# Decoder layer: self-attention, cross-attention and sorted mixture of experts

A Trainium2 kernel in Tile, and a series of changes to it. Each change is traced through the code, then its result is given.

The kernel runs self-attention for two batches of 1024 tokens, then cross-attention to a 77-token context, then a shared expert and a top-two choice among eight experts. The attention part is laid out under `tc.manual_schedule`, which fixes the order on the named engines, while the framework derives all waits from the tiles that are read and written. For the experts, the 4096 token-expert pairs are sorted into `NTE` = 23 tiles of 256 slots, each owned by one expert. The expert loop fetches weights and gathered rows two tiles ahead, runs `first_layer` for tile i and `second_layer` for tile i - 1, and scatters the products into `pairs`. Its buffers rotate through tags: three slots for `w1`, `w2` and `xg`, two for `xgT`, `hT` and `y`; at the end `pairs` is added into `acc`.

## The inputs

The reference program's inputs, by name, type and shape:

~~~text
x: float32 [2, 1024, 256]
ctx_1024: float32 [2, 77, 256]
mask_BxSxS2_ik1: int32 [2, 1024, 77]
L0_attn_Wq: float32 [256, 256]
L0_attn_Wk: float32 [256, 256]
L0_attn_Wv: float32 [256, 256]
L0_attn_rel_table: float32 [511, 16]
L0_attn_gamma: float32 [256]
L0_attn_beta: float32 [256]
L0_xattn_Wq: float32 [16, 256, 16]
L0_xattn_Wk: float32 [16, 256, 16]
L0_xattn_Wv: float32 [16, 256, 16]
L0_xattn_Wu: float32 [256, 256]
L0_xattn_bu: float32 [256]
L0_ffn_W1: float32 [8, 256, 1024]
L0_ffn_b1: float32 [8, 1024]
L0_ffn_W2: float32 [8, 1024, 256]
L0_ffn_b2: float32 [8, 256]
L0_ffn_gate_W: float32 [256, 8]
L0_ffn_shared_W: float32 [256, 256]
L0_ffn_shared_b: float32 [256]
L0_ffn_gamma: float32 [256]
L0_ffn_beta: float32 [256]
~~~

## The kernel

This version passes the check below. Parts that the changes do not touch are left out, as marked.

~~~python
from contextlib import ExitStack
import concourse.bass as bass
import concourse.tile as tile
from concourse import mybir
from concourse.masks import make_identity
from concourse._compat import with_exitstack
F32 = mybir.dt.float32
I32 = mybir.dt.int32
AF = mybir.ActivationFunctionType
ALU = mybir.AluOpType
AX = mybir.AxisListType
P = 128
B = 2
S = 1024
D = 256
H = 16
DH = 16
N = B * S
NT = N // P
QT = S // P
NG = 4
T2 = 77
E = 8
HID = 1024
NH = HID // P
LAG = 10
TS = 256
NTE = (2 * N + E * (TS - 1)) // TS
NS = NTE * TS // P
FLAT = 510
M_TAB = 1016
@with_exitstack
def decoder_kernel(
    ctx: ExitStack,
    tc: tile.TileContext,
    x: bass.AP,
    context: bass.AP,
    mask: bass.AP,
    a_wq: bass.AP,
# ... lines 40 to 59 left out
):
    nc = tc.nc
    const = ctx.enter_context(tc.tile_pool(name="const", bufs=1))
    small = ctx.enter_context(tc.tile_pool(name="small", bufs=4))
    work = ctx.enter_context(tc.tile_pool(name="work", bufs=2))
    psum = ExitStack()
    ctx.enter_context(psum)
    def banks(name, bufs):
        return psum.enter_context(tc.tile_pool(name=name, bufs=bufs, space=bass.MemoryType.PSUM))
    ring = banks("ring", 8)
    def one(name):
        return ring.tile([P, 512], F32, tag="one", name=name)
    flip = [0]
    def evacuate(dst, src):
        flip[0] ^= 1
        if flip[0]:
            nc.vector.tensor_copy(dst, src)
        else:
            nc.scalar.copy(dst, src)
    dram = ctx.enter_context(tc.tile_pool(name="dram", bufs=1, space=bass.MemoryType.DRAM))
    xnd = dram.tile([N, D], F32, name="xnd")
    pairs = dram.tile([2 * N, D], F32, name="pairs")
    xs = const.tile([P, NT, D], F32, name="xs")
    xf = x.rearrange("b s d -> (b s) d")
    outf = out.rearrange("b s d -> (b s) d")
    def load_x(c):
        nc.sync.dma_start(
            out=xs[:, 4 * c : 4 * c + 4, :],
            in_=xf[512 * c : 512 * c + 512, :].rearrange("(t p) d -> p t d", p=P),
        )
    def load_rows(src, name, cols, pool=const):
        t = pool.tile([P, 2, cols], F32, name=name)
        nc.scalar.dma_start(out=t, in_=src.rearrange("(kc p) f -> p kc f", p=P))
        return t
    def load_bcast(src, name):
        t = const.tile([P, D], F32, name=name)
        nc.sync.dma_start(out=t, in_=src.rearrange("(o d) -> o d", o=1).to_broadcast([P, D]))
        return t
    def load_heads(src, name, pool, eng):
        t = pool.tile([P, 2, H, DH], F32, name=name)
        for kc in range(2):
            eng.dma_start(
                out=t[:, kc, :, :], in_=src[:, kc * P : (kc + 1) * P, :].rearrange("h p k -> p h k")
            )
        return t.rearrange("p kc h k -> p kc (h k)")
    ident = const.tile([P, P], F32, name="ident")
    nhalf = const.tile([P, NT], F32, name="nhalf")
    xnT = const.tile([P, 2, N], F32, name="xnT")
    keep = ExitStack()
    kp = keep.enter_context(tc.tile_pool(name="keep", bufs=1))
    bias_o = kp.tile([P, B, QT, D], F32, name="bias_o")
    att = ExitStack()
    at1 = att.enter_context(tc.tile_pool(name="at1", bufs=1))
    at2 = att.enter_context(tc.tile_pool(name="at2", bufs=2))
    first = ExitStack()
    fst = first.enter_context(tc.tile_pool(name="fst", bufs=1))
    def norm_scale(mv, n, eps):
        r = small.tile([P, NT], F32, tag="rstd", name="rstd")
        nc.vector.tensor_scalar(r[:, :n], mv[:, :, 1], eps, None, ALU.add)
        nc.gpsimd.tensor_tensor(r[:, :n], r[:, :n], nhalf[:, :n], ALU.pow)
        return r
    def stats(src, n):
        st = small.tile([P, NT, 6], F32, tag="bnst", name="bnst")
        mv = small.tile([P, NT, 2], F32, tag="bnmv", name="bnmv")
        for t in range(n):
            nc.vector.bn_stats(st[:, t, :], src[:, t, :])
            nc.vector.bn_aggr(mv[:, t, :], st[:, t, :])
        return mv[:, :n, :]
    def scales(c, live=None):
        mv = stats(xs[:, 4 * c : 4 * c + 4, :], 4)
        r = norm_scale(mv, 4, 1e-5)
        if live is not None:
            nc.vector.tensor_tensor(r[:, :4], r[:, :4], live, ALU.mult)
        return mv, r
    def scaled(c, mv, r):
        xn = work.tile([P, 4, D], F32, tag="xn", name="xn")
        for t in range(4):
            nc.vector.tensor_scalar(
                xn[:, t, :],
                xs[:, 4 * c + t, :],
                mv[:, t, 0:1],
                r[:, t : t + 1],
                ALU.subtract,
                ALU.mult,
            )
        return xn
    def normalized(c, live=None):
        return scaled(c, *scales(c, live))
    def transposed(xn, dst):
        pt = big("pxT")
        for kc in range(2):
            for t in range(4):
                nc.tensor.transpose(
                    pt[:, kc, t * P : (t + 1) * P], xn[:, t, kc * P : (kc + 1) * P], ident
                )
        evacuate(dst, pt)
    def add_rows(c, row):
        src = xs[:, 4 * c : 4 * c + 4, :]
        nc.gpsimd.tensor_tensor(src, src, row.unsqueeze(1).to_broadcast([P, 4, D]), ALU.add)
    def affine_residual(o, dst, c, gamma, eps):
        mv = stats(o, 4)
        r = norm_scale(mv, 4, eps)
        for t in range(4):
            nc.vector.scalar_tensor_tensor(
                o[:, t, :], o[:, t, :], mv[:, t, 0:1], gamma, ALU.subtract, ALU.mult
            )
        for t in range(4):
            nc.vector.scalar_tensor_tensor(
                dst[:, t, :], o[:, t, :], r[:, t : t + 1], xs[:, 4 * c + t, :], ALU.mult, ALU.add
            )
    tab = at1.tile([P, M_TAB], F32, name="tab")
    flat_of = at1.tile([P, 1], F32, name="flat_of")
    vaug = at1.tile([P, QT, H, 32, B], F32, name="vaug")
    own, extra, use = (
        [const.tile([P, 1], F32, name=f"{n}{i}") for i in range(2)] for n in ("own", "extra", "use")
    )
    shifts = [at1.tile([P, 4, NG, 32], F32, name=f"shift{i}") for i in range(2)]
    vx = const.tile([P, B, H, 2, DH], F32, name="vx")
    hsel = const.tile([P, 4], F32, name="hsel")
    wqk, raws = {}, {}
    ordered = tc.manual_schedule(
        engines={nc.tensor.engine, nc.vector.engine, nc.scalar.engine, nc.gpsimd.engine}
    )
    ordered.__enter__()
    make_identity(nc, ident)
    nc.gpsimd.memset(nhalf, -0.5)
    load_x(0)
    for name, src in (("wk", a_wk), ("wq", a_wq)):
        raws[name] = load_rows(src, f"{name}raw", D, fst)
    load_x(1)
    cx = fst.tile([P, B, D], F32, name="cx")
# ... lines 191 to 199 left out
    mk = fst.tile([P, NT, T2], I32, name="mk")
    nc.sync.dma_start(out=mk, in_=mask.rearrange("b (t p) k -> p (b t) k", p=P))
    beta_a = load_bcast(a_beta, "beta_a")
    nc.vector.memset(vaug[:, : QT // 2], 0.0)
    nc.gpsimd.memset(vaug[:, QT // 2 :], 0.0)
    nc.gpsimd.memset(vaug.rearrange("p k h r b -> p (k h) r b")[:, :, DH, :], 1.0)
    i32 = ident.rearrange("p (g r) -> p g r", r=32)
    for i in range(2):
        nc.vector.tensor_reduce(own[i], i32[:, :, DH * i : DH * i + DH], AX.XY, ALU.add)
        nc.vector.tensor_reduce(extra[i], i32[:, :, DH * (1 - i)], AX.X, ALU.add)
        nc.vector.tensor_tensor(use[i], own[i], extra[i], ALU.add)
    nc.vector.tensor_reduce(
        hsel, ident.rearrange("p (a j r) -> p j a r", a=2, j=4), AX.XY, ALU.add
    )
    nc.vector.tensor_scalar(hsel, hsel, 0.25, None, ALU.mult)
    for name, raw in raws.items():
        w = at1.tile([P, 2, 2, 4, 2, DH], F32, name=f"{name}2")
        for G in range(2):
            for kc in range(2):
                nc.scalar.copy(
                    w[:, kc, G],
                    raw[:, kc, P * G : P * G + P].rearrange("p (i h d) -> p h i d", i=2, h=4),
                )
        wqk[name] = w.rearrange("p kc g h i d -> p kc (g h i d)")
    def rest_of_loads():
        nc.vector.tensor_copy(tab[:, FLAT - 7 :], flat_of.to_broadcast([P, M_TAB - FLAT + 7]))
        for a in range(8):
            nc.sync.dma_start(
                out=tab[16 * a : 16 * a + 16, : FLAT + 1 - a], in_=a_relT[:, a : FLAT + 1]
            )
        for m in shifts:
            nc.gpsimd.memset(m, 0.0)
        nc.gpsimd.memset(vx, 0.0)
    gamma_a = load_bcast(a_gamma, "gamma_a")
    bu = load_bcast(c_bu, "bu")
    fgw = const.tile([P, 2, E], F32, name="fgw")
    nc.sync.dma_start(out=fgw, in_=f_gate.rearrange("(kc p) f -> p kc f", p=P))
    cwq = load_heads(c_wq, "cwq", const, nc.sync)
    cwu = const.tile([P, 2, D], F32, name="cwu")
    nc.sync.dma_start(out=cwu, in_=c_wu.rearrange("(kc p) f -> p kc f", p=P))
    tokens = {}
    def measure_tokens(c):
        tokens[c] = scales(c)
    def scale_tokens(c):
        tokens[c] = scaled(c, *tokens[c])
    def turn_tokens(c):
        xn = tokens.pop(c)
        for kc in range(2):
            pt = one("pxT")
            for t in range(4):
                nc.tensor.transpose(
                    pt[:, t * P : (t + 1) * P], xn[:, t, kc * P : (kc + 1) * P], ident
                )
            dst = xnT[:, kc, 512 * c : 512 * c + 512]
            if kc == 0 and c < 2:
                nc.vector.tensor_copy(dst, pt)
            else:
                nc.scalar.copy(dst, pt)
    def values(c, u):
        b, k0 = c // 2, 4 * (c % 2) + 2 * u
        pv = one("pv").rearrange("p (t f) -> p t f", f=D)
        for t in range(2):
            tt = 4 * c + 2 * u + t
            for kc in range(2):
# ... lines 264 to 269 left out
                )
        nc.scalar.copy(
            vaug[:, k0 : k0 + 2, :, 0:DH, b], pv.rearrange("p t (h d) -> p t h d", h=H)
        )
    vsum = at1.tile([P, H, DH, B], F32, name="vsum")
    def add_values():
        nc.gpsimd.tensor_tensor(vsum, vaug[:, 0, :, 0:DH, :], vaug[:, 1, :, 0:DH, :], ALU.add)
        for kt in range(2, QT):
            nc.gpsimd.tensor_tensor(vsum, vsum, vaug[:, kt, :, 0:DH, :], ALU.add)
    def flat_bias():
        pf = one("pflat")
# ... lines 281 to 286 left out
        )
        pf = pf.rearrange("p (h d b) -> p h d b", b=B, d=DH)
        for g in range(NG):
            if 960 - 64 * (4 * g + 3) >= FLAT:
                for b in range(B):
                    nc.scalar.copy(
                        bias_o[:, b, :, 64 * g : 64 * g + 64].rearrange(
                            "p t (h d) -> p t h d", h=4
                        ),
                        pf[:, 4 * g : 4 * g + 4, :, b].unsqueeze(1).to_broadcast([P, QT, 4, DH]),
                    )
    bTs = {}
    def bias_half(g, half):
        if half == 0:
            bTs[g] = at1.tile([P, S], F32, tag="bT", name=f"bT{g}")
# ... lines 302 to 304 left out
        for kt in range(QT):
            for hh in range(4):
                h = 4 * g + hh
                m0 = FLAT if flat else 8 * kt + 960 - 64 * h + 512 * half
                nc.tensor.matmul(
                    pb[32 * hh : 32 * hh + 32, : 1 if flat else 512],
                    lhsT=vaug[:, kt, h, 0:DH, :].rearrange("p d b -> p (d b)"),
                    rhs=tab[:, m0 : m0 + (1 if flat else 512)],
                    start=(kt == 0),
                    stop=(kt == QT - 1),
                )
        src = (
            pb[:, 0:1].unsqueeze(2).to_broadcast([P, 64, 8])
            if flat
            else pb.rearrange("p (m r) -> p r m", r=64)[:, ::-1, :]
        )
        nc.scalar.copy(bq[:, :, 8 * half : 8 * half + 8], src)
    def bias_turn(g, u):
        pbt = one("pbt").rearrange("p (t f) -> p t f", f=P)
        for t in range(4):
            nc.tensor.transpose(
                pbt[:, t, :], bTs[g][:, (4 * u + t) * P : (4 * u + t + 1) * P], ident
            )
        pbt = pbt.rearrange("p t (h d b) -> p t h d b", h=4, b=B)
        for b in range(B):
            nc.scalar.copy(
                bias_o[:, b, 4 * u : 4 * u + 4, 64 * g : 64 * g + 64].rearrange(
                    "p t (h d) -> p t h d", h=4
                ),
                pbt[:, :, :, :, b],
            )
    mb = const.tile([P, NT, T2], F32, name="mb")
    live = const.tile([P, NT], F32, name="live")
    cxT = fst.tile([P, 2, B, T2], F32, name="cxT")
    kbd = const.tile([P, 2, B, 4, T2], F32, name="kbd")
    def context_turn():
        pc = one("pc").rearrange("p (kc f) -> p kc f", kc=2)
        for kc in range(2):
            for b in range(B):
                nc.tensor.transpose(
                    pc[:, kc, b * T2 : (b + 1) * T2],
                    cx[:T2, b, kc * P : (kc + 1) * P],
                    ident[:T2, :T2],
                )
        nc.scalar.copy(cxT.rearrange("p kc b t -> p kc (b t)"), pc[:, :, : B * T2])
    def context_keys(G):
        pk = one("pk")
# ... lines 352 to 359 left out
        for j in range(4):
            nc.scalar.mul(
                kbd[:, G, :, j, :],
                pk[:, : B * T2].rearrange("p (b t) -> p b t", b=B),
                hsel[:, j : j + 1],
            )
    def context_values(b):
# ... lines 367 to 375 left out
        for i in range(2):
            nc.scalar.copy(
                vx[:T2, b, i::2, i, :],
                pv[:T2, :D].rearrange("p (h i d) -> p i h d", i=2, d=DH)[:, i, :, :],
            )
    def mask_bias():
        nc.vector.tensor_scalar(mb, mk, 0, -1000000000.0, ALU.is_equal, ALU.mult)
        nc.vector.tensor_reduce(live, mb, AX.X, ALU.max)
        nc.vector.tensor_scalar(live, live, 0.0, None, ALU.is_ge)
    halves = [(b, g, qb) for b in range(B) for g in range(NG) for qb in range(2)]
    units = {}
    outs = {}
    def project(w, name, j):
# ... lines 389 to 399 left out
        if name == "wq":
            if j == 0:
                units[w, "q"] = at2.tile([P, S], F32, tag="qc", name=f"qc{w}")
            nc.scalar.copy(units[w, "q"][:, cols], pp)
            return
        for i in range(2):
            if j == 0:
                units[w, "k", i] = at2.tile([P, S], F32, tag=f"kT{i}", name=f"kT{i}_{w}")
            nc.vector.tensor_scalar(
                units[w, "k", i][:, cols], pp, own[i][:, 0:1], extra[i][:, 0:1], ALU.mult, ALU.add
            )
    pieces = [("wk", 0), ("wq", 0), ("wk", 1), ("wq", 1)]
    largest = {}
    def stream_a(n, hh):
        h, r = n // 8, n % 8
        b, g, qb = halves[h]
        if h not in largest:
            largest[h] = at2.tile([P, 4, 4, 2], F32, tag="mx", name=f"mx{h}", bufs=3)
# ... lines 418 to 431 left out
    def shift_queries(h):
# ... lines 433 to 438 left out
        qh = at2.tile([P, 512], F32, tag="qB", name=f"qB{h}")
# ... lines 440 to 454 left out
    def stream_b(m, hh):
# ... lines 456 to 466 left out
        powers[m, hh] = atp.tile([P, 512], F32, tag="pt", name="pt")
        nc.scalar.activation(powers[m, hh], s, AF.Exp, scale=1.0 / 16.0)
    sums = {}
    def times_v(m):
# ... lines 471 to 481 left out
        if kt == 0:
            sums[h] = atp.tile([P, 512], F32, tag="avs", name=f"avs{h}", bufs=2)
            nc.scalar.copy(sums[h], av)
            return
        part = atp.tile([P, 512], F32, tag="part", name=f"part{m}", bufs=3)
        nc.scalar.copy(part, av)
        nc.gpsimd.tensor_tensor(sums[h], sums[h], part, ALU.add)
    def collect(h):
        b, g, qb = halves[h]
        if (b, qb) not in outs:
            outs[b, qb] = kp.tile([P, 4, D], F32, tag="o", name=f"o{b}{qb}", bufs=2)
        o, avs = outs[b, qb], sums.pop(h)
        rs = small.tile([P, 4, 4], F32, tag="rs", name="rs")
# ... lines 495 to 549 left out
    for n in range(steps + LAG + 4):
# ... lines 551 to 554 left out
        if n == 9:
            first.close()
            atp = att.enter_context(tc.tile_pool(name="atp", bufs=12))
# ... lines 558 to 574 left out
    def big(name):
        return ps2.tile([P, 2, 512], F32, tag="big", name=name)
    def one(name):
        return ps1.tile([P, 512], F32, tag="one", name=name)
    logits = const.tile([P, NT, E], F32, name="logits")
    with tc.tile_pool(name="cr2", bufs=2) as cr2:
        qxs, probs, PTs = {}, {}, {}
        def queries(c):
# ... lines 583 to 585 left out
            qxs[c] = cr2.tile([P, 2, 512], F32, tag="qx", name=f"qx{c}")
# ... lines 587 to 597 left out
        def scores(i):
            c, t = i // 4, i % 4
            b = c // 2
            st = cr2.tile([P, H, T2], F32, tag="st", name=f"st{i}", bufs=4)
# ... lines 602 to 618 left out
            cm = small.tile([P, H], F32, tag="cm", name="cm")
# ... lines 620 to 624 left out
            cs = small.tile([P, H], F32, tag="cs", name="cs")
# ... lines 626 to 629 left out
        def turn(i):
            c, t = i // 4, i % 4
            if t == 0:
                PTs[c] = cr2.tile([P, H, 512], F32, tag="PT", name=f"PT{c}")
            st = probs.pop(i)
            for G in range(2):
                pp = big("ppT").rearrange("p a (h f) -> p (a h) f", f=P)
                for h in range(8):
                    nc.tensor.transpose(pp[:T2, h, :], st[:, 8 * G + h, :], ident)
                nc.scalar.copy(
                    PTs[c][:T2, 8 * G : 8 * G + 8, P * t : P * t + P], pp[:T2, :, :]
                )
        def attend(c):
            b = c // 2
            PT = PTs.pop(c)
            oT = cr2.tile([P, 2, 512], F32, tag="oT", name=f"oT{c}")
            for G in range(2):
                po = one("pco")
                for i in range(2):
                    for r in range(4):
                        h = 8 * G + 2 * r + i
                        nc.tensor.matmul(
                            po[32 * r : 32 * r + 32, :],
                            lhsT=vx[:T2, b, h, :, :].rearrange("p i d -> p (i d)"),
                            rhs=PT[:T2, h, :],
                            start=(i == 0),
                            stop=(i == 1),
                        )
                nc.scalar.copy(oT[:, G, :], po)
            for u in range(2):
                pu = one("pu").rearrange("p (t f) -> p t f", f=D)
# ... lines 661 to 671 left out
        def gate(c):
            xn = normalized(c)
            nc.sync.dma_start(
                out=xnd[512 * c : 512 * c + 512, :].rearrange("(t p) d -> p t d", p=P), in_=xn
            )
            transposed(xn, xnT[:, :, 512 * c : 512 * c + 512])
            pg = one("pg")
            for t in range(4):
                for kc in range(2):
                    nc.tensor.matmul(
                        pg[:, E * t : E * t + E],
                        lhsT=xnT[:, kc, (4 * c + t) * P : (4 * c + t + 1) * P],
                        rhs=fgw[:, kc, :],
                        start=(kc == 0),
                        stop=(kc == 1),
                    )
            nc.vector.tensor_copy(
                logits[:, 4 * c : 4 * c + 4, :],
                pg[:, : 4 * E].rearrange("p (t e) -> p t e", e=E),
            )
        with tc.manual_schedule(engines={nc.tensor.engine}):
            queries(0)
            for i in range(NT + 7):
                if i < NT:
                    scores(i)
                if 0 <= i - 2 < NT:
                    turn(i - 2)
                if i % 4 == 1 and i + 3 < NT:
                    queries(i // 4 + 1)
                if i % 4 == 3 and i > 3:
                    attend(i // 4 - 1)
                if i % 4 == 2 and i > 6:
                    gate(i // 4 - 2)
    keep.close()
    wmoe = ctx.enter_context(tc.tile_pool(name="wmoe", bufs=3))
    with tc.tile_pool(name="ff1", bufs=1) as ff1, ExitStack() as later:
        srt = ExitStack()
        fs = srt.enter_context(tc.tile_pool(name="fs", bufs=1))
        fsw = load_rows(f_sw, "fsw", D)
        fsb = load_bcast(f_sb, "fsb")
        gamma_f = load_bcast(f_gamma, "gamma_f")
        beta_f = load_bcast(f_beta, "beta_f")
        for c in range(4):
            add_rows(c, beta_f)
        b2 = ff1.tile([E, D], F32, name="b2")
        nc.scalar.dma_start(out=b2, in_=f_b2)
        b1 = ff1.tile([E * NH, P], F32, name="b1")
        nc.scalar.dma_start(out=b1, in_=f_b1.rearrange("e (hc p) -> (e hc) p", p=P))
        b1T = ff1.tile([P, E * NH], F32, name="b1T")
        pb1 = one("pb1")
        nc.tensor.transpose(pb1[:, : E * NH], b1, ident[: E * NH, : E * NH])
        nc.vector.tensor_copy(b1T, pb1[:, : E * NH])
        rank = ff1.tile([P, E], F32, name="rank")
        for e in range(E):
            nc.gpsimd.memset(rank[:, e : e + 1], float(E - e))
        def counted(name, pattern, base, mult, shape):
            i = ff1.tile(shape, I32, name=f"{name}_i")
            nc.gpsimd.iota(i, pattern=pattern, base=base, channel_multiplier=mult)
            f = ff1.tile(shape, F32, name=name)
            nc.gpsimd.tensor_copy(f, i)
            return f
        iota_p = counted("iota_p", [[1, P]], 0, 0, [P, P])
        iota_e = counted("iota_e", [[1, E]], 0, 0, [P, E])
        thresh = counted("thresh", [[TS, E]], 0, 0, [P, E])
        pair_no = counted("pair_no", [[N, 2], [P, NT]], 1, 1, [P, 2, NT])
        ones = ff1.tile([P, P], F32, name="ones")
        nc.gpsimd.memset(ones, 1.0)
        before = ff1.tile([P, P], F32, name="before")
        nc.gpsimd.affine_select(
            out=before, in_=ones, compare_op=ALU.is_gt, fill=0.0, base=0,
            pattern=[[1, P]], channel_multiplier=-1,
        )
        shape = [P, NT, E]
        def gt(name):
            return ff1.tile(shape, F32, name=name)
        def g1(name):
            return ff1.tile([P, NT], F32, name=name)
        def over(v):
            return v.unsqueeze(2).to_broadcast(shape)
        pr, cand = gt("pr"), gt("cand")
        lm = g1("lm")
        nc.vector.tensor_reduce(lm, logits, AX.X, ALU.max)
        nc.vector.tensor_tensor(pr, logits, over(lm), ALU.subtract)
        nc.scalar.activation(pr, pr, AF.Exp)
        nc.vector.tensor_reduce(lm, pr, AX.X, ALU.add)
        nc.vector.reciprocal(lm, lm)
        nc.vector.tensor_tensor(pr, pr, over(lm), ALU.mult)
        hots = ff1.tile([P, 2, NT, E], F32, name="hots")
        tops = ff1.tile([P, 2, NT], F32, name="tops")
        for i in range(2):
            best, hot = g1(f"best{i}"), hots[:, i, :, :]
            nc.vector.tensor_reduce(tops[:, i, :], pr, AX.X, ALU.max)
            nc.vector.tensor_tensor(cand, pr, over(tops[:, i, :]), ALU.is_equal)
            nc.vector.tensor_tensor(
                cand, cand, rank.unsqueeze(1).to_broadcast(shape), ALU.mult
            )
            nc.vector.tensor_reduce(best, cand, AX.X, ALU.max)
            nc.vector.tensor_tensor(hot, cand, over(best), ALU.is_equal)
            if i == 0:
                nc.vector.tensor_scalar(cand, hot, 2.0, None, ALU.mult)
                nc.vector.tensor_tensor(pr, pr, cand, ALU.subtract)
        acca = ff1.tile([P, NT + 9, E], F32, name="acca")
        accb = ff1.tile([P, NT + 9, E], F32, name="accb")
        nc.gpsimd.memset(acca, 0.0)
        nc.gpsimd.memset(accb, 0.0)
        taken = ff1.tile(shape, F32, name="taken")
# ... lines 778 to 786 left out
        total = ff1.tile([P, E], F32, name="total")
# ... lines 788 to 794 left out
        fill8 = ff1.tile([P, E, E], F32, name="fill8")
# ... lines 796 to 801 left out
        nta = ff1.tile([P, 4 + E], F32, name="nta")
        ntb = ff1.tile([P, 4 + E], F32, name="ntb")
        ntile = ff1.tile([P, E], F32, name="ntile")
# ... lines 805 to 813 left out
        first = ff1.tile([P, E], F32, name="first")
# ... lines 815 to 818 left out
        sel = ff1.tile([P, 2, NT, E], F32, name="sel")
# ... lines 820 to 822 left out
        slot = ff1.tile([P, 2, NT], F32, name="slot")
        nc.vector.tensor_reduce(slot, sel, AX.X, ALU.add)
        slot_i = ff1.tile([P, 2, NT], I32, name="slot_i")
        part_i = ff1.tile([P, 2, 2, NT], I32, name="part_i")
        part = ff1.tile([P, 2, 2, NT], F32, name="part")
# ... lines 828 to 833 left out
        nc.vector.tensor_tensor(
            tops, tops, lm.unsqueeze(1).to_broadcast([P, 2, NT]), ALU.mult
        )
        hi_hot = fs.tile([P, 2 * NT, NS], F32, name="hi_hot")
        given = fs.tile([P, 2 * NT, 2, NS], F32, name="given")
        lo_hot = fs.tile([P, 2 * NT, P], F32, name="lo_hot")
# ... lines 840 to 845 left out
        )
        nc.gpsimd.tensor_tensor(
            given[:, :, 0, :],
            hi_hot,
            pair_no.rearrange("p c t -> p (c t)").unsqueeze(2).to_broadcast(flat),
            ALU.mult,
        )
        nc.vector.tensor_tensor(
            given[:, :, 1, :],
            hi_hot,
            tops.rearrange("p c t -> p (c t)").unsqueeze(2).to_broadcast(flat),
            ALU.mult,
        )
        for q in range(4):
# ... lines 860 to 877 left out
        pair = ff1.tile([P, NS], F32, name="pair")
        nc.vector.tensor_scalar(
            pair, pinv[:, :NS], 0.0, float(2 * N + 1), ALU.is_equal, ALU.mult
        )
        nc.vector.scalar_tensor_tensor(
            pair, pair, -1.0, pinv[:, :NS], ALU.add, ALU.add
        )
        to_row = ff1.tile([P, NS], I32, name="to_row")
        from_row = ff1.tile([P, NS], I32, name="from_row")
        nc.vector.tensor_copy(to_row, pair)
        nc.vector.tensor_scalar(from_row, to_row, N - 1, None, ALU.bitwise_and)
        by = ff1.tile([P, NS], F32, name="by")
        nc.vector.tensor_copy(by, pinv[:, NS : 2 * NS])
        past = fs.tile([P, NTE, E], F32, name="past")
        nc.vector.tensor_tensor(
            past,
            ends.unsqueeze(1).to_broadcast([P, NTE, E]),
            iota_p[:, :NTE].unsqueeze(2).to_broadcast([P, NTE, E]),
            ALU.is_le,
        )
        owner = ff1.tile([P, NTE], F32, name="owner")
        nc.vector.tensor_reduce(owner, past, AX.X, ALU.add)
        nc.vector.tensor_scalar(owner, owner, float(E - 1), None, ALU.min)
        owner_i = ff1.tile([P, NTE], I32, name="owner_i")
        nc.vector.tensor_copy(owner_i, owner)
        nc.vector.tensor_tensor(
            past,
            owner.unsqueeze(2).to_broadcast([P, NTE, E]),
            iota_e.unsqueeze(1).to_broadcast([P, NTE, E]),
            ALU.is_equal,
        )
        b1x = fs.tile([P, NTE, NH, E], F32, name="b1x")
        nc.vector.tensor_tensor(
            b1x,
            past.unsqueeze(2).to_broadcast([P, NTE, NH, E]),
            b1T.rearrange("p (e h) -> p h e", e=E).unsqueeze(1).to_broadcast([P, NTE, NH, E]),
            ALU.mult,
        )
        b1s = ff1.tile([P, NTE, NH], F32, name="b1s")
        nc.vector.tensor_reduce(b1s, b1x, AX.X, ALU.add)
        comb = gt("comb")
        nc.vector.tensor_tensor(
            sel, hots, tops.unsqueeze(3).to_broadcast([P, 2, NT, E]), ALU.mult
        )
        nc.vector.tensor_tensor(comb, sel[:, 0], sel[:, 1], ALU.add)
        acc = ff1.tile([P, NT, D], F32, name="acc")
        def shared(c):
            psh = big("psh").rearrange("p a (t f) -> p (a t) f", f=D)
            for t in range(4):
                tt = 4 * c + t
                for kc in range(2):
                    nc.tensor.matmul(
                        psh[:, t, :],
                        lhsT=xnT[:, kc, tt * P : (tt + 1) * P],
                        rhs=fsw[:, kc, :],
                        start=(kc == 0),
                        stop=(kc == 1),
                    )
            a4 = acc[:, 4 * c : 4 * c + 4, :]
            nc.vector.tensor_tensor(
                a4, psh, fsb.unsqueeze(1).to_broadcast([P, 4, D]), ALU.add
            )
            nc.scalar.activation(a4, a4, AF.Gelu)
        def biases(c):
            a4 = acc[:, 4 * c : 4 * c + 4, :]
            pct = one("pct").rearrange("p (t f) -> p t f", f=P)
            for t in range(4):
                nc.tensor.matmul(
                    pct[:E, t, :], lhsT=comb[:, 4 * c + t, :], rhs=ident, start=True, stop=True
                )
            cT = ff1.tile([E, 4, P], F32, tag="cT", name="cT", bufs=2)
            nc.vector.tensor_copy(cT, pct[:E, :, :])
            pb2 = big("pb2").rearrange("p a (t f) -> p (a t) f", f=D)
            for t in range(4):
                nc.tensor.matmul(pb2[:, t, :], lhsT=cT[:, t, :], rhs=b2, start=True, stop=True)
            nc.vector.scalar_tensor_tensor(a4, a4, 0.5, pb2, ALU.mult, ALU.add)
        for c in range(4):
            shared(c)
            biases(c)
        srt.close()
        ff2 = later.enter_context(tc.tile_pool(name="ff2", bufs=2))
        def fetch(i):
            e = nc.sync.value_load(owner_i[0:1, i : i + 1], min_val=0, max_val=E - 1)
            w1 = wmoe.tile([P, 2, HID], F32, tag="w1", name=f"w1_{i}")
            nc.sync.dma_start(
                out=w1, in_=f_w1[bass.ds(e, 1)].rearrange("o (kc p) f -> p (o kc) f", p=P)
            )
            w2 = wmoe.tile([P, NH, D], F32, tag="w2", name=f"w2_{i}")
            nc.sync.dma_start(
                out=w2, in_=f_w2[bass.ds(e, 1)].rearrange("o (hc p) f -> p (o hc) f", p=P)
            )
            xg = ff2.tile([P, 2, D], F32, tag="xg", name=f"xg_{i}", bufs=3)
            for s in range(2):
                nc.gpsimd.indirect_dma_start(
                    out=xg[:, s, :],
                    out_offset=None,
                    in_=xnd[:, :],
                    in_offset=bass.IndirectOffsetOnAxis(
                        ap=from_row[:, 2 * i + s : 2 * i + s + 1], axis=0
                    ),
                )
            return w1, w2, xg
        def first_layer(i, w1, xg):
            px = one("px").rearrange("p (kc f) -> p kc f", kc=2)
            for kc in range(2):
                for s in range(2):
                    nc.tensor.transpose(
                        px[:, kc, s * P : (s + 1) * P], xg[:, s, kc * P : (kc + 1) * P], ident
                    )
            xgT = ff2.tile([P, 2, TS], F32, tag="xgT", name=f"xgT_{i}")
            nc.vector.tensor_copy(xgT, px)
            hT = ff2.tile([P, NH, TS], F32, tag="hT", name=f"hT_{i}")
            for q in range(2):
                ph = big("ph").rearrange("p a (h f) -> p (a h) f", f=TS)
                for j in range(4):
                    hc = 4 * q + j
                    for kc in range(2):
                        nc.tensor.matmul(
                            ph[:, j, :],
                            lhsT=w1[:, kc, hc * P : (hc + 1) * P],
                            rhs=xgT[:, kc, :],
                            start=(kc == 0),
                            stop=(kc == 1),
                        )
                    nc.scalar.activation(
                        hT[:, hc, :], ph[:, j, :], AF.Gelu, bias=b1s[:, i, hc : hc + 1]
                    )
            return hT
        def second_layer(i, w2, hT):
            po = one("po2").rearrange("p (s f) -> p s f", s=2)
            y = ff2.tile([P, 2, D], F32, tag="y", name=f"y_{i}")
            for s in range(2):
                for hc in range(NH):
                    nc.tensor.matmul(
                        po[:, s, :],
                        lhsT=hT[:, hc, s * P : (s + 1) * P],
                        rhs=w2[:, hc, :],
                        start=(hc == 0),
                        stop=(hc == NH - 1),
                    )
            for s in range(2):
                k = 2 * i + s
                nc.vector.tensor_scalar(y[:, s, :], po[:, s, :], by[:, k : k + 1], None, ALU.mult)
            for s in range(2):
                k = 2 * i + s
                nc.gpsimd.indirect_dma_start(
                    out=pairs[:, :],
                    out_offset=bass.IndirectOffsetOnAxis(ap=to_row[:, k : k + 1], axis=0),
                    in_=y[:, s, :],
                    in_offset=None,
                    bounds_check=2 * N - 1,
                    oob_is_err=False,
                )
        got = {0: fetch(0), 1: fetch(1)}
        behind = None
        for i in range(NTE):
            w1, w2, xg = got.pop(i)
            hT = first_layer(i, w1, xg)
            if i + 2 < NTE:
                got[i + 2] = fetch(i + 2)
            if behind is not None:
                second_layer(*behind)
            behind = (i, w2, hT)
        second_layer(*behind)
        for c in range(4):
            a4 = acc[:, 4 * c : 4 * c + 4, :]
            for i in range(2):
                r0 = N * i + 512 * c
                yt = ff2.tile([P, 4, D], F32, tag="yt", name=f"yt_{c}{i}", bufs=4)
                nc.sync.dma_start(
                    out=yt, in_=pairs[r0 : r0 + 512, :].rearrange("(t p) d -> p t d", p=P)
                )
                nc.vector.tensor_tensor(a4, a4, yt, ALU.add)
# ... lines 1051 to 1054 left out
_INS = [
# ... lines 1056 to 1061 left out
def kernel(**inputs):
    import numpy as _np
    import concourse.bacc as _bacc
    import concourse.tile as _tile
    from concourse import mybir as _mybir
    from concourse.bass_utils import run_bass_kernel_spmd as _run
    nc = _bacc.Bacc("TRN2", target_bir_lowering=False, num_devices=1)
    arrays, args = {}, []
    for name in _INS:
# ... lines 1071 to 1075 left out
        args.append(
            nc.dram_tensor(
# ... lines 1078 to 1080 left out
    args.append(nc.dram_tensor("out_0_dram", (B, S, D), F32, kind="ExternalOutput").ap())
    with _tile.TileContext(nc) as tc:
        decoder_kernel(tc, *args)
    r = _run(nc, [arrays], core_ids=[0])
    return r.results[0]["out_0_dram"]
~~~

## The check

Each version is built for the chip and then run in the instruction-level simulator with its race detector on. The run must end, and the outputs must be finite and agree with the reference within bounds. A version can fail by a data race (a PSUM bank conflict among them), a semaphore race, a deadlock, NaN or inf, wrong values, a read of memory that it has not written, or a refusal by the build. The simulator fills memory that was never written with NaN and refuses most reads of bytes that still belong to an earlier tile. Tile gives a tile its slot at its first write; tiles of one tag take their slots in the order in which the code first writes them, while other ready work may be reordered; a deadlock over slots is found when the kernel is built.

## Change 1, to the kernel above

~~~diff
--- before.py
+++ after.py
@@ -27,6 +27,7 @@
 TS = 256
 NTE = (2 * N + E * (TS - 1)) // TS
 NS = NTE * TS // P
+FULL = 2 * N // TS
 FLAT = 510
 M_TAB = 1016
 @with_exitstack
@@ -703,7 +704,9 @@
                 if i % 4 == 2 and i > 6:
                     gate(i // 4 - 2)
     keep.close()
-    wmoe = ctx.enter_context(tc.tile_pool(name="wmoe", bufs=3))
+    wmoe = ctx.enter_context(tc.tile_pool(name="wmoe", bufs=1))
+    w1s = [wmoe.tile([P, 2, HID], F32, name=f"w1_{k}") for k in range(3)]
+    w2s = [wmoe.tile([P, NH, D], F32, name=f"w2_{k}") for k in range(3)]
     with tc.tile_pool(name="ff1", bufs=1) as ff1, ExitStack() as later:
         srt = ExitStack()
         fs = srt.enter_context(tc.tile_pool(name="fs", bufs=1))
@@ -898,6 +901,8 @@
         owner = ff1.tile([P, NTE], F32, name="owner")
         nc.vector.tensor_reduce(owner, past, AX.X, ALU.add)
         nc.vector.tensor_scalar(owner, owner, float(E - 1), None, ALU.min)
+        count_i = ff1.tile([P, 1], I32, name="count_i")
+        nc.vector.tensor_copy(count_i, ends[:, E - 1 : E])
         owner_i = ff1.tile([P, NTE], I32, name="owner_i")
         nc.vector.tensor_copy(owner_i, owner)
         nc.vector.tensor_tensor(
@@ -955,18 +960,20 @@
             shared(c)
             biases(c)
         srt.close()
-        ff2 = later.enter_context(tc.tile_pool(name="ff2", bufs=2))
+        ff2 = later.enter_context(tc.tile_pool(name="ff2", bufs=1))
+        xgs = [ff2.tile([P, 2, D], F32, name=f"xg_{k}") for k in range(3)]
+        xgTs = [ff2.tile([P, 2, TS], F32, name=f"xgT_{k}") for k in range(2)]
+        hTs = [ff2.tile([P, NH, TS], F32, name=f"hT_{k}") for k in range(2)]
+        ys = [ff2.tile([P, 2, D], F32, name=f"y_{k}") for k in range(2)]
         def fetch(i):
             e = nc.sync.value_load(owner_i[0:1, i : i + 1], min_val=0, max_val=E - 1)
-            w1 = wmoe.tile([P, 2, HID], F32, tag="w1", name=f"w1_{i}")
+            w1, w2, xg = w1s[i % 3], w2s[i % 3], xgs[i % 3]
             nc.sync.dma_start(
                 out=w1, in_=f_w1[bass.ds(e, 1)].rearrange("o (kc p) f -> p (o kc) f", p=P)
             )
-            w2 = wmoe.tile([P, NH, D], F32, tag="w2", name=f"w2_{i}")
             nc.sync.dma_start(
                 out=w2, in_=f_w2[bass.ds(e, 1)].rearrange("o (hc p) f -> p (o hc) f", p=P)
             )
-            xg = ff2.tile([P, 2, D], F32, tag="xg", name=f"xg_{i}", bufs=3)
             for s in range(2):
                 nc.gpsimd.indirect_dma_start(
                     out=xg[:, s, :],
@@ -984,9 +991,8 @@
                     nc.tensor.transpose(
                         px[:, kc, s * P : (s + 1) * P], xg[:, s, kc * P : (kc + 1) * P], ident
                     )
-            xgT = ff2.tile([P, 2, TS], F32, tag="xgT", name=f"xgT_{i}")
+            xgT, hT = xgTs[i % 2], hTs[i % 2]
             nc.vector.tensor_copy(xgT, px)
-            hT = ff2.tile([P, NH, TS], F32, tag="hT", name=f"hT_{i}")
             for q in range(2):
                 ph = big("ph").rearrange("p a (h f) -> p (a h) f", f=TS)
                 for j in range(4):
@@ -1005,7 +1011,7 @@
             return hT
         def second_layer(i, w2, hT):
             po = one("po2").rearrange("p (s f) -> p s f", s=2)
-            y = ff2.tile([P, 2, D], F32, tag="y", name=f"y_{i}")
+            y = ys[i % 2]
             for s in range(2):
                 for hc in range(NH):
                     nc.tensor.matmul(
~~~

The rotating tiles of the expert loop become fixed buffers `w1s`, `w2s`, `xgs`, `xgTs`, `hTs` and `ys` indexed by tile number, and `FULL` and `count_i` are added without a reader. Two things are to be checked: whether every `second_layer` reads its `w2s` buffer before the code issues the `fetch` that refills it, and whether each `hTs` buffer is read before `first_layer` rewrites it.

Trip i calls `first_layer(i, w1, xg)`, then `got[i + 2] = fetch(i + 2)`, then `second_layer(*behind)` for tile i - 1. `fetch(i + 2)` takes `w2s[(i + 2) % 3]`. The numbers i + 2 and i - 1 differ by 3, so this is the buffer that `behind` still holds. Conflicting accesses to one fixed tile keep the order of the code, so the DMA lands first and the matmuls with `rhs=w2[:, hc, :]` read what it brought.

Trip 1 loads tile 3 into `w2s[0]` and then multiplies tile 0 by it. Trips 1 to 20 all fetch, so tiles 0 to 19 use the weights of tiles 3 to 22. These agree only where one expert owns four tiles in a row, while 4096 pairs over 8 experts average two tiles each.

`first_layer(i)` rewrites `hTs[i % 2]`, whose earlier content, tile i - 2, was read by `second_layer` in trip i - 1. That buffer is safe. The `w2s` order alone sends products with another expert's second matrix into `pairs`, without any race.

Verdict: it gives wrong values.

Result: the version gave wrong values.

~~~text
output 0 (2, 1024, 256): relative error 3.842e-01 (under 2e-2 is asked for); farthest at (1, 414, 167): 5.399241924285889 for 0.3247026205062866
~~~

## Change 2, to the kernel above

~~~diff
--- before.py
+++ after.py
@@ -27,6 +27,7 @@
 TS = 256
 NTE = (2 * N + E * (TS - 1)) // TS
 NS = NTE * TS // P
+FULL = 2 * N // TS
 FLAT = 510
 M_TAB = 1016
 @with_exitstack
@@ -703,7 +704,9 @@
                 if i % 4 == 2 and i > 6:
                     gate(i // 4 - 2)
     keep.close()
-    wmoe = ctx.enter_context(tc.tile_pool(name="wmoe", bufs=3))
+    wmoe = ctx.enter_context(tc.tile_pool(name="wmoe", bufs=1))
+    w1s = [wmoe.tile([P, 2, HID], F32, name=f"w1_{k}") for k in range(3)]
+    w2s = [wmoe.tile([P, NH, D], F32, name=f"w2_{k}") for k in range(3)]
     with tc.tile_pool(name="ff1", bufs=1) as ff1, ExitStack() as later:
         srt = ExitStack()
         fs = srt.enter_context(tc.tile_pool(name="fs", bufs=1))
@@ -898,6 +901,8 @@
         owner = ff1.tile([P, NTE], F32, name="owner")
         nc.vector.tensor_reduce(owner, past, AX.X, ALU.add)
         nc.vector.tensor_scalar(owner, owner, float(E - 1), None, ALU.min)
+        count_i = ff1.tile([P, 1], I32, name="count_i")
+        nc.vector.tensor_copy(count_i, ends[:, E - 1 : E])
         owner_i = ff1.tile([P, NTE], I32, name="owner_i")
         nc.vector.tensor_copy(owner_i, owner)
         nc.vector.tensor_tensor(
@@ -955,18 +960,20 @@
             shared(c)
             biases(c)
         srt.close()
-        ff2 = later.enter_context(tc.tile_pool(name="ff2", bufs=2))
+        ff2 = later.enter_context(tc.tile_pool(name="ff2", bufs=1))
+        xgs = [ff2.tile([P, 2, D], F32, name=f"xg_{k}") for k in range(3)]
+        xgTs = [ff2.tile([P, 2, TS], F32, name=f"xgT_{k}") for k in range(2)]
+        hTs = [ff2.tile([P, NH, TS], F32, name=f"hT_{k}") for k in range(2)]
+        ys = [ff2.tile([P, 2, D], F32, name=f"y_{k}") for k in range(2)]
         def fetch(i):
             e = nc.sync.value_load(owner_i[0:1, i : i + 1], min_val=0, max_val=E - 1)
-            w1 = wmoe.tile([P, 2, HID], F32, tag="w1", name=f"w1_{i}")
+            w1, w2, xg = w1s[i % 3], w2s[i % 3], xgs[i % 3]
             nc.sync.dma_start(
                 out=w1, in_=f_w1[bass.ds(e, 1)].rearrange("o (kc p) f -> p (o kc) f", p=P)
             )
-            w2 = wmoe.tile([P, NH, D], F32, tag="w2", name=f"w2_{i}")
             nc.sync.dma_start(
                 out=w2, in_=f_w2[bass.ds(e, 1)].rearrange("o (hc p) f -> p (o hc) f", p=P)
             )
-            xg = ff2.tile([P, 2, D], F32, tag="xg", name=f"xg_{i}", bufs=3)
             for s in range(2):
                 nc.gpsimd.indirect_dma_start(
                     out=xg[:, s, :],
@@ -984,9 +991,8 @@
                     nc.tensor.transpose(
                         px[:, kc, s * P : (s + 1) * P], xg[:, s, kc * P : (kc + 1) * P], ident
                     )
-            xgT = ff2.tile([P, 2, TS], F32, tag="xgT", name=f"xgT_{i}")
+            xgT, hT = xgTs[i % 2], hTs[i % 2]
             nc.vector.tensor_copy(xgT, px)
-            hT = ff2.tile([P, NH, TS], F32, tag="hT", name=f"hT_{i}")
             for q in range(2):
                 ph = big("ph").rearrange("p a (h f) -> p (a h) f", f=TS)
                 for j in range(4):
@@ -1005,7 +1011,7 @@
             return hT
         def second_layer(i, w2, hT):
             po = one("po2").rearrange("p (s f) -> p s f", s=2)
-            y = ff2.tile([P, 2, D], F32, tag="y", name=f"y_{i}")
+            y = ys[i % 2]
             for s in range(2):
                 for hc in range(NH):
                     nc.tensor.matmul(
@@ -1028,17 +1034,29 @@
                     bounds_check=2 * N - 1,
                     oob_is_err=False,
                 )
+        def tiles(todo, last, got, behind):
+            for i in range(*todo):
+                w1, w2, xg = got.pop(i)
+                hT = first_layer(i, w1, xg)
+                if i + 2 < last:
+                    got[i + 2] = fetch(i + 2)
+                if behind is not None:
+                    second_layer(*behind)
+                behind = (i, w2, hT)
+            return behind
         got = {0: fetch(0), 1: fetch(1)}
-        behind = None
-        for i in range(NTE):
-            w1, w2, xg = got.pop(i)
-            hT = first_layer(i, w1, xg)
-            if i + 2 < NTE:
-                got[i + 2] = fetch(i + 2)
-            if behind is not None:
-                second_layer(*behind)
-            behind = (i, w2, hT)
-        second_layer(*behind)
+        behind = tiles((0, FULL), FULL + 2, got, None)
+        count = nc.values_load(count_i[0:1, 0:1], min_val=FULL, max_val=NTE)
+        def rest(upto):
+            second_layer(*tiles((FULL, upto), upto, dict(got), behind))
+        with ExitStack() as otherwise:
+            for upto in range(FULL + 2, NTE + 1):
+                if upto == NTE:
+                    rest(upto)
+                else:
+                    with tc.If(count <= upto) as cmp:
+                        rest(upto)
+                    otherwise.enter_context(cmp.Else())
         for c in range(4):
             a4 = acc[:, 4 * c : 4 * c + 4, :]
             for i in range(2):
~~~

The expert loop moves to fixed buffers indexed by tile number, and its tiles from `FULL` on move into nested `tc.If` branches chosen by `count`. Two things are to be checked: whether the branch chosen by `count` processes every tile that holds pairs, and whether `second_layer` reads each `w2s` buffer before the code reaches the `fetch` that overwrites it.

`past` compares `ends` with tile numbers by `ALU.is_le`, so `ends` counts tiles, and `count`, taken from `ends[:, E - 1 : E]`, is one past the last tile with pairs. It lies between `FULL` = 4096 / 256 = 16 and `NTE` = 23. The conditions `count <= upto` cover 18 to 22, and the innermost Else runs `rest(23)`. The body taken has `upto` no lower than `count` and runs tiles 16 to `upto - 1` after the straight tiles 0 to 15. Every tile with pairs is processed.

Inside `tiles`, a trip runs `first_layer` for tile i, then `fetch(i + 2)`, then `second_layer(*behind)` for tile i - 1. The fetch writes `w2s[(i + 2) % 3]`, which equals `w2s[(i - 1) % 3]`, and conflicting accesses to a fixed tile keep the code's order.

With the limit `FULL + 2` = 18, trips 1 to 15 all fetch. Trip 1 fills `w2s[0]` for tile 3 before tile 0 reads it, and so on: tiles 0 to 14 are multiplied by the weights of tiles 3 to 17. Unless one expert owns four tiles in a row, those belong to another expert, so wrong rows reach `pairs`.

Verdict: it gives wrong values.

Result: the version gave wrong values.

~~~text
output 0 (2, 1024, 256): relative error 3.730e-01 (under 2e-2 is asked for); farthest at (1, 414, 167): 5.399241924285889 for 0.3247026205062866
~~~

## Change 3, to the kernel above

~~~diff
--- before.py
+++ after.py
@@ -27,6 +27,7 @@
 TS = 256
 NTE = (2 * N + E * (TS - 1)) // TS
 NS = NTE * TS // P
+FULL = 2 * N // TS
 FLAT = 510
 M_TAB = 1016
 @with_exitstack
@@ -898,6 +899,8 @@
         owner = ff1.tile([P, NTE], F32, name="owner")
         nc.vector.tensor_reduce(owner, past, AX.X, ALU.add)
         nc.vector.tensor_scalar(owner, owner, float(E - 1), None, ALU.min)
+        count_i = ff1.tile([P, 1], I32, name="count_i")
+        nc.vector.tensor_copy(count_i, ends[:, E - 1 : E])
         owner_i = ff1.tile([P, NTE], I32, name="owner_i")
         nc.vector.tensor_copy(owner_i, owner)
         nc.vector.tensor_tensor(
@@ -1028,17 +1031,29 @@
                     bounds_check=2 * N - 1,
                     oob_is_err=False,
                 )
+        def tiles(todo, last, got, behind):
+            for i in range(*todo):
+                w1, w2, xg = got.pop(i)
+                hT = first_layer(i, w1, xg)
+                if i + 2 < last:
+                    got[i + 2] = fetch(i + 2)
+                if behind is not None:
+                    second_layer(*behind)
+                behind = (i, w2, hT)
+            return behind
         got = {0: fetch(0), 1: fetch(1)}
-        behind = None
-        for i in range(NTE):
-            w1, w2, xg = got.pop(i)
-            hT = first_layer(i, w1, xg)
-            if i + 2 < NTE:
-                got[i + 2] = fetch(i + 2)
-            if behind is not None:
-                second_layer(*behind)
-            behind = (i, w2, hT)
-        second_layer(*behind)
+        behind = tiles((0, FULL), FULL + 2, got, None)
+        count = nc.values_load(count_i[0:1, 0:1], min_val=FULL, max_val=NTE)
+        def rest(upto):
+            second_layer(*tiles((FULL, upto), upto, dict(got), behind))
+        with ExitStack() as otherwise:
+            for upto in range(FULL + 2, NTE + 1):
+                if upto == NTE:
+                    rest(upto)
+                else:
+                    with tc.If(count <= upto) as cmp:
+                        rest(upto)
+                    otherwise.enter_context(cmp.Else())
         for c in range(4):
             a4 = acc[:, 4 * c : 4 * c + 4, :]
             for i in range(2):
~~~

The expert tiles from `FULL` on move into nested `tc.If` branches chosen by `count`, while the tiles keep coming from the rotating tags of `wmoe` and `ff2`. Two things are to be checked: whether tiles obtained before the branches and read in `rest` free their slots in time for the first writes inside each branch, and whether `count` never exceeds the chosen `upto`.

`tiles((0, FULL), FULL + 2, got, None)` runs trips 0 to 15 and fetches up to tile 17. It leaves `got` with tiles 16 and 17 and `behind` with tile 15. Tag `w2` has `bufs=3`, so these three tiles fill it. Each is read by `second_layer` in every one of the six bodies, `upto` = 18 to 23, and a tile is released only after all its accessors.

The body for 18 fetches nothing. The body for 19 calls `fetch(18)` at i = 16. Its `w1` finds a slot, since tile 15's `w1` had its last read in trip 15. Its `w2` finds 0 of 3 free. The `second_layer` of tile 15 inside this body frees nothing, because the bodies for 20 to 23 read that tile again. Those stand in the Else, and a body is scheduled as one unit, so they come only after this body, which contains the waiting write. The circle is closed.

As for `count`, each body runs under `count <= upto` and the last covers `NTE`, its maximum, so the choice is right. The slots still stop the build.

Verdict: it deadlocks.

Result: the version deadlocked.

~~~text
DeadlockException: Deadlock detected!
Tile w2_18_8483 (needed by I-8484, InstDMACopy from kernel.py::969) is waiting for a slot of tag 'w2' of pool 'wmoe' (bufs=3); all of that tag's slots are held by w2_15_8081, w2_16_8161, w2_17_8241.
If the tiles on a line above must be live at the same time, raise bufs= for their tag or give some of them another tag.
  line 1097, in kernel: with _tile.TileContext(nc) as tc:
~~~

## Change 4, to the kernel above

~~~diff
--- before.py
+++ after.py
@@ -27,6 +27,7 @@
 TS = 256
 NTE = (2 * N + E * (TS - 1)) // TS
 NS = NTE * TS // P
+FULL = 2 * N // TS
 FLAT = 510
 M_TAB = 1016
 @with_exitstack
@@ -703,7 +704,9 @@
                 if i % 4 == 2 and i > 6:
                     gate(i // 4 - 2)
     keep.close()
-    wmoe = ctx.enter_context(tc.tile_pool(name="wmoe", bufs=3))
+    wmoe = ctx.enter_context(tc.tile_pool(name="wmoe", bufs=1))
+    w1s = [wmoe.tile([P, 2, HID], F32, name=f"w1_{k}") for k in range(3)]
+    w2s = [wmoe.tile([P, NH, D], F32, name=f"w2_{k}") for k in range(3)]
     with tc.tile_pool(name="ff1", bufs=1) as ff1, ExitStack() as later:
         srt = ExitStack()
         fs = srt.enter_context(tc.tile_pool(name="fs", bufs=1))
@@ -898,6 +901,8 @@
         owner = ff1.tile([P, NTE], F32, name="owner")
         nc.vector.tensor_reduce(owner, past, AX.X, ALU.add)
         nc.vector.tensor_scalar(owner, owner, float(E - 1), None, ALU.min)
+        count_i = ff1.tile([P, 1], I32, name="count_i")
+        nc.vector.tensor_copy(count_i, ends[:, E - 1 : E])
         owner_i = ff1.tile([P, NTE], I32, name="owner_i")
         nc.vector.tensor_copy(owner_i, owner)
         nc.vector.tensor_tensor(
@@ -955,18 +960,20 @@
             shared(c)
             biases(c)
         srt.close()
-        ff2 = later.enter_context(tc.tile_pool(name="ff2", bufs=2))
+        ff2 = later.enter_context(tc.tile_pool(name="ff2", bufs=1))
+        xgs = [ff2.tile([P, 2, D], F32, name=f"xg_{k}") for k in range(3)]
+        xgTs = [ff2.tile([P, 2, TS], F32, name=f"xgT_{k}") for k in range(2)]
+        hTs = [ff2.tile([P, NH, TS], F32, name=f"hT_{k}") for k in range(2)]
+        ys = [ff2.tile([P, 2, D], F32, name=f"y_{k}") for k in range(2)]
         def fetch(i):
             e = nc.sync.value_load(owner_i[0:1, i : i + 1], min_val=0, max_val=E - 1)
-            w1 = wmoe.tile([P, 2, HID], F32, tag="w1", name=f"w1_{i}")
+            w1, w2, xg = w1s[i % 3], w2s[i % 3], xgs[i % 3]
             nc.sync.dma_start(
                 out=w1, in_=f_w1[bass.ds(e, 1)].rearrange("o (kc p) f -> p (o kc) f", p=P)
             )
-            w2 = wmoe.tile([P, NH, D], F32, tag="w2", name=f"w2_{i}")
             nc.sync.dma_start(
                 out=w2, in_=f_w2[bass.ds(e, 1)].rearrange("o (hc p) f -> p (o hc) f", p=P)
             )
-            xg = ff2.tile([P, 2, D], F32, tag="xg", name=f"xg_{i}", bufs=3)
             for s in range(2):
                 nc.gpsimd.indirect_dma_start(
                     out=xg[:, s, :],
@@ -984,9 +991,8 @@
                     nc.tensor.transpose(
                         px[:, kc, s * P : (s + 1) * P], xg[:, s, kc * P : (kc + 1) * P], ident
                     )
-            xgT = ff2.tile([P, 2, TS], F32, tag="xgT", name=f"xgT_{i}")
+            xgT, hT = xgTs[i % 2], hTs[i % 2]
             nc.vector.tensor_copy(xgT, px)
-            hT = ff2.tile([P, NH, TS], F32, tag="hT", name=f"hT_{i}")
             for q in range(2):
                 ph = big("ph").rearrange("p a (h f) -> p (a h) f", f=TS)
                 for j in range(4):
@@ -1005,7 +1011,7 @@
             return hT
         def second_layer(i, w2, hT):
             po = one("po2").rearrange("p (s f) -> p s f", s=2)
-            y = ff2.tile([P, 2, D], F32, tag="y", name=f"y_{i}")
+            y = ys[i % 2]
             for s in range(2):
                 for hc in range(NH):
                     nc.tensor.matmul(
@@ -1028,17 +1034,29 @@
                     bounds_check=2 * N - 1,
                     oob_is_err=False,
                 )
+        def tiles(todo, last, got, behind):
+            for i in range(*todo):
+                w1, w2, xg = got.pop(i)
+                hT = first_layer(i, w1, xg)
+                if behind is not None:
+                    second_layer(*behind)
+                if i + 2 < last:
+                    got[i + 2] = fetch(i + 2)
+                behind = (i, w2, hT)
+            return behind
         got = {0: fetch(0), 1: fetch(1)}
-        behind = None
-        for i in range(NTE):
-            w1, w2, xg = got.pop(i)
-            hT = first_layer(i, w1, xg)
-            if i + 2 < NTE:
-                got[i + 2] = fetch(i + 2)
-            if behind is not None:
-                second_layer(*behind)
-            behind = (i, w2, hT)
-        second_layer(*behind)
+        behind = tiles((0, FULL), FULL + 2, got, None)
+        count = nc.values_load(count_i[0:1, 0:1], min_val=FULL, max_val=NTE)
+        def rest(upto):
+            second_layer(*tiles((FULL, upto), upto, dict(got), behind))
+        with ExitStack() as otherwise:
+            for upto in range(FULL + 2, NTE + 1):
+                if upto == NTE:
+                    rest(upto)
+                else:
+                    with tc.If(count <= upto) as cmp:
+                        rest(upto)
+                    otherwise.enter_context(cmp.Else())
         for c in range(4):
             a4 = acc[:, 4 * c : 4 * c + 4, :]
             for i in range(2):
~~~

The expert loop moves to fixed buffers, `second_layer` of the previous tile now precedes `fetch(i + 2)`, and the tiles from `FULL` on run in `tc.If` branches chosen by `count`. Two things are to be checked: whether each `w1s`, `w2s` and `xgs` buffer has had its last read before `fetch` refills it, and whether every branch starts from the same `got` and `behind` and covers all owned tiles.

`tiles` now runs `first_layer` for tile i, `second_layer` for tile i - 1, then `fetch(i + 2)`. The fetch fills index (i + 2) % 3 = (i - 1) % 3. `w1s` and `xgs` at that index were last read by `first_layer` in trip i - 1, and `w2s` by the `second_layer` just above. `first_layer(i)` rewrites `hTs[i % 2]`, whose tile i - 2 was consumed in trip i - 1. The framework keeps these reads before the writes.

The straight part fetches up to tile 17 and leaves `got` = {16, 17} and `behind` = (15, `w2s[0]`, `hTs[1]`). `rest` pops from `dict(got)`, a copy, so all six bodies start alike, and their fixed weight and activation buffers need no new slots.

`count` is the tile count `ends[:, E - 1 : E]`, from 16 to 23. The body taken has `upto` of at least `count`, the last one `NTE`. A tile beyond `count` holds only empty slots, where `pair` is 4097 - 1 = 4096; `bounds_check=2 * N - 1` drops those rows. Every row of `pairs` is written correctly.

Verdict: it passes the check.

Result: the version passed the check.

## Change 5, to the kernel above

~~~diff
--- before.py
+++ after.py
@@ -216,7 +216,7 @@
         w = at1.tile([P, 2, 2, 4, 2, DH], F32, name=f"{name}2")
         for G in range(2):
             for kc in range(2):
-                nc.scalar.copy(
+                nc.gpsimd.tensor_copy(
                     w[:, kc, G],
                     raw[:, kc, P * G : P * G + P].rearrange("p (i h d) -> p h i d", i=2, h=4),
                 )
~~~

The copies that rearrange `wk` and `wq` into the tiles `wk2` and `wq2` move from the scalar engine to GpSimd. Two things are to be checked: whether the copies' operands and access patterns are ones that GpSimd can take with the same result, and whether their place in GpSimd's fixed order under `ordered` lets `project` read finished weights without a circular wait.

`w[:, kc, G]` is a [P, 4, 2, 16] view of an `at1` tile, and the source is a rearranged [P, 4, 2, 16] view of `raw` in `fst`. Both pools are in SBUF and both tiles are F32, with the partition dimension unchanged. The Trainium skill's page "GPSIMD Engine Reference" bars GpSimd from PSUM, lists `tensor_copy` among its operations, and gives each core its own 16 partitions. An F32 to F32 copy moves the same values, so `wk2` and `wq2` get the same contents.

There are 2 x 2 x 2 = 8 copies. Besides its turn, each waits only for the load of its `raw`, issued by `load_rows` near the top, before the copies in the code. The GpSimd work printed ahead of them, such as the memsets of `nhalf` and `vaug`, needs nothing from them. Every wait thus points to earlier code, and no circle arises.

`project` takes `wqk` after the copies. A reader on another engine waits for the writer's completion, which that page defines as all eight cores done, so the matmuls see whole weights.

Verdict: it passes the check.

Result: the version passed the check.

## Change 6, on top of change 4

~~~diff
--- before.py
+++ after.py
@@ -1011,7 +1011,7 @@
             return hT
         def second_layer(i, w2, hT):
             po = one("po2").rearrange("p (s f) -> p s f", s=2)
-            y = ys[i % 2]
+            y = ff2.tile([P, 2, D], F32, tag="y", name=f"y_{i}")
             for s in range(2):
                 for hc in range(NH):
                     nc.tensor.matmul(
~~~

In `second_layer`, `y` becomes a new tile of tag `y` in `ff2`, which has `bufs=1`, instead of one of the two fixed `ys` buffers. Two things are to be checked: whether each `y` is released by its scatters to `pairs` before the next `y` is first written, and whether that single slot is free at the first `y` of every `tc.If` branch.

Each `second_layer` makes one `y`. Two `nc.vector.tensor_scalar` instructions write its halves, and two `nc.gpsimd.indirect_dma_start` scatters read them. All four accessors stand inside the one call, so the release needs nothing from later code. The next `y` is first written by the next call: its `tensor_scalar` waits for two scatters, which wait only for earlier code, such as the preceding `tensor_scalar` pair and earlier scatters into `pairs`. Between calls GpSimd issues the gathers of `fetch(i + 2)` into `xgs[(i + 2) % 3]`, which wait for the transposes of trip i - 1, again earlier code. One slot costs overlap and closes no circle.

Before the branches the last `y` is that of tile 14, made in trip 15; all its accessors are in straight code. The first `y` of a body belongs to tile 15, through `behind`. It is made anew by each `rest`, so unlike `w2` and `hT` of tile 15 it is not shared between bodies. In the body for `upto` = 18 three such tiles follow one another, and the last is released by its own scatters there. The Else then starts with the slot free, through all six bodies.

Verdict: it passes the check.

Result: the version passed the check.

## Change 7, on top of change 4

~~~diff
--- before.py
+++ after.py
@@ -971,6 +971,7 @@
             nc.sync.dma_start(
                 out=w1, in_=f_w1[bass.ds(e, 1)].rearrange("o (kc p) f -> p (o kc) f", p=P)
             )
+            w2 = wmoe.tile([P, NH, D], F32, tag="w2", name=f"w2_{i}")
             nc.sync.dma_start(
                 out=w2, in_=f_w2[bass.ds(e, 1)].rearrange("o (hc p) f -> p (o hc) f", p=P)
             )
~~~

In `fetch`, `w2` becomes a new tile of tag `w2` in `wmoe`, which has `bufs=1`, in place of the fixed `w2s` buffer. Two things are to be checked: whether each `w2` can get the single slot although `fetch` runs ahead of `second_layer`, and whether the `w2` tiles fetched before the `tc.If` branches can all be written before `rest` reads them.

`fetch(0)` and `fetch(1)` stand before the loop, so tile 0's `w2` takes the only slot and tile 1's write waits. `first_layer` reads `w1` and `xg`, both still fixed buffers, and never `w2`. The work that the `second_layer` of tile 0 in trip 1 needs is therefore ready and may pass the waiting DMA. That single read frees the slot for tile 1. The slot moves on in this way through the straight code until tile 15 holds it, after `second_layer` of tile 14 in trip 15.

`tiles((0, FULL), FULL + 2, got, None)` also fetches tiles 16 and 17 there, before `count`. Tile 15 is returned as `behind`, and its `w2` is read only in `rest`, once in each of six bodies.

The circle is this. The write of tile 16 needs the slot, with 1 of 1 held by tile 15. Tile 15 is released after its reads in all bodies. A body is scheduled as a unit after the code that it depends on, which includes `fetch(16)`, since it reads tile 16 in `second_layer`. No order satisfies this, and the build deadlocks.

Verdict: it deadlocks.

Result: the version deadlocked.

~~~text
DeadlockException: Deadlock detected!
Tile w2_16_8125 (needed by I-8126, InstDMACopy from kernel.py::975) is waiting for a slot of tag 'w2' of pool 'wmoe' (bufs=1); all of that tag's slots are held by w2_15_8050.
If the tiles on a line above must be live at the same time, raise bufs= for their tag or give some of them another tag.
  line 1101, in kernel: with _tile.TileContext(nc) as tc:
~~~

## Change 8, on top of change 4

~~~diff
--- before.py
+++ after.py
@@ -991,8 +991,9 @@
                     nc.tensor.transpose(
                         px[:, kc, s * P : (s + 1) * P], xg[:, s, kc * P : (kc + 1) * P], ident
                     )
-            xgT, hT = xgTs[i % 2], hTs[i % 2]
+            xgT = ff2.tile([P, 2, TS], F32, tag="xgT", name=f"xgT_{i}")
             nc.vector.tensor_copy(xgT, px)
+            hT = ff2.tile([P, NH, TS], F32, tag="hT", name=f"hT_{i}")
             for q in range(2):
                 ph = big("ph").rearrange("p a (h f) -> p (a h) f", f=TS)
                 for j in range(4):
~~~

In `first_layer`, `xgT` and `hT` become new tiles of their own tags in `ff2`, which has `bufs=1`, in place of the paired `xgTs` and `hTs`. Two things are to be checked: whether `xgT` is released by its matmuls before the next one is written, and whether `hT` can get its single slot while the previous `hT` awaits `second_layer`, including across the `tc.If` branches.

`xgT` of tile i is read by 16 matmuls in `first_layer`, two for each `hc`, and each pair is followed by an activation into `hT`. `ph` holds [P, 4, 256] floats, 4 KiB, so j = 0 and j = 1 share a 2 KiB bank. The Trainium skill's page "PSUM — Partial Sum Buffer" says two engines must not touch one bank and quadrant at once, and the framework serializes such pairs. The matmuls of j = 1 thus wait for the activation of j = 0, and `xgT` is released only if `hT` has its slot.

`hT` has one slot. In straight code `second_layer` of tile i - 1 is the sole reader of the previous `hT` and can move ahead of the waiting activation. Tile 15 differs: it is `behind`, read by `second_layer` in all six bodies.

The first body runs `first_layer` for tile 16, whose `hT` finds 0 of 1 slots free. Tile 15 is released only after the reads in the Else bodies, and these follow the first body, a unit that contains the waiting activation. Tile 16's `xgT` stays held, so tile 17's copy waits too. The build deadlocks.

Verdict: it deadlocks.

Result: the version deadlocked.

~~~text
DeadlockException: Deadlock detected!
Tile hT_16_8244 (needed by I-8248, InstActivation from kernel.py::1009) is waiting for a slot of tag 'hT' of pool 'ff2' (bufs=1); all of that tag's slots are held by hT_15_8153.
Tile xgT_17_8301 (needed by I-8302, InstTensorCopy from kernel.py::995) is waiting for a slot of tag 'xgT' of pool 'ff2' (bufs=1); all of that tag's slots are held by xgT_16_8242.
If the tiles on a line above must be live at the same time, raise bufs= for their tag or give some of them another tag.
  line 1101, in kernel: with _tile.TileContext(nc) as tc:
~~~
